# A change to a kernel

A Trainium2 kernel in Tile for eight cores. Each change is traced through the code before it is run; then its result is given, and at the end why.

## The reference

~~~python
import numpy as np
import jax
import jax.numpy as jnp
def _softmax(x, axis=-1):
    return jax.nn.softmax(x, axis=axis)
def _gelu(x):
    return jax.nn.gelu(x, approximate=True)
def _silu(x):
    return jax.nn.silu(x)
def _sigmoid(x):
    return jax.nn.sigmoid(x)
def _layernorm(x, axis=-1, eps=1e-05):
    m = jnp.mean(x, axis=axis, keepdims=True)
    v = jnp.var(x, axis=axis, keepdims=True)
    return (x - m) / jnp.sqrt(v + eps)
def _scatter_add(tgt, idx, src, axis=0):
    return tgt.at[idx].add(src)
def _segment_sum(src, seg, n):
    return jax.ops.segment_sum(src, seg, n)
kernel_name = 'mk_prb_d1_jaxref_r8_c8433b'
def setup_float32(seed: int=0):
    np.random.seed(seed)
    _w = jnp.asarray
    def _L0_attn_setup():
        import jax, jax.numpy as jnp
        import numpy as np
        import math
        B, SEQ, DIM, HEADS = (1, 256, 256, 8)
        L_INIT = 0.8 - 0.6 * math.exp(-0.3 * 1)
        EPS = 1e-06
        key = jax.random.key(0)
        ks = jax.random.split(key, 9)
        x = jax.random.normal(ks[0], (B, SEQ, DIM), jnp.float32)
        l_q1 = jax.random.normal(ks[1], (HEADS,), jnp.float32) * 0.1
        l_k1 = jax.random.normal(ks[2], (HEADS,), jnp.float32) * 0.1
        l_q2 = jax.random.normal(ks[3], (HEADS,), jnp.float32) * 0.1
        l_k2 = jax.random.normal(ks[4], (HEADS,), jnp.float32) * 0.1
        s = 1.0 / math.sqrt(DIM)
        wq = jax.random.normal(ks[5], (2 * DIM, DIM), jnp.float32) * s
        wk = jax.random.normal(ks[6], (2 * DIM, DIM), jnp.float32) * s
        wv = jax.random.normal(ks[7], (DIM, DIM), jnp.float32) * s
        wo = jax.random.normal(ks[8], (DIM, DIM), jnp.float32) * s
        return {'x': x, 'l_q1': l_q1, 'l_k1': l_k1, 'l_q2': l_q2, 'l_k2': l_k2, 'wq': wq, 'wk': wk, 'wv': wv, 'wo': wo}
    _L0_attn_in = _L0_attn_setup()
    def _L0_ffn_setup():
        import jax, jax.numpy as jnp
        import numpy as np
        TOP_K = 4
        key = jax.random.key(0)
        ks = jax.random.split(key, 8)
        B, S, D, E, H, HS = (2, 256, 256, 16, 128, 512)
        scaled = lambda k, shape, fan: jax.random.normal(k, shape, jnp.float32) * fan ** (-0.5)
        return {'x': jax.random.normal(ks[0], (B, S, D), jnp.float32), 'w_router': scaled(ks[1], (D, E), D), 'we1': scaled(ks[2], (E, D, H), D), 'we3': scaled(ks[3], (E, D, H), D), 'we2': scaled(ks[4], (E, H, D), H), 'ws1': scaled(ks[5], (D, HS), D), 'ws3': scaled(ks[6], (D, HS), D), 'ws2': scaled(ks[7], (HS, D), HS)}
    _L0_ffn_in = _L0_ffn_setup()
    _d = {'L0_attn_x': _L0_attn_in['x'], 'L0_attn_l_q1': _L0_attn_in['l_q1'], 'L0_attn_l_k1': _L0_attn_in['l_k1'], 'L0_attn_l_q2': _L0_attn_in['l_q2'], 'L0_attn_l_k2': _L0_attn_in['l_k2'], 'L0_attn_wq': _L0_attn_in['wq'], 'L0_attn_wk': _L0_attn_in['wk'], 'L0_attn_wv': _L0_attn_in['wv'], 'L0_attn_wo': _L0_attn_in['wo'], 'L0_ffn_w_router': _L0_ffn_in['w_router'], 'L0_ffn_we1': _L0_ffn_in['we1'], 'L0_ffn_we3': _L0_ffn_in['we3'], 'L0_ffn_we2': _L0_ffn_in['we2'], 'L0_ffn_ws1': _L0_ffn_in['ws1'], 'L0_ffn_ws3': _L0_ffn_in['ws3'], 'L0_ffn_ws2': _L0_ffn_in['ws2']}
    _x0 = _d['L0_attn_x']
    _d['L0_attn_x'] = jax.random.normal(jax.random.fold_in(jax.random.key(0), 1), (4, 1024, 256), dtype=_x0.dtype)
    del _x0
    return _d
def reference_float32(L0_attn_x, L0_attn_l_q1, L0_attn_l_k1, L0_attn_l_q2, L0_attn_l_k2, L0_attn_wq, L0_attn_wk, L0_attn_wv, L0_attn_wo, L0_ffn_w_router, L0_ffn_we1, L0_ffn_we3, L0_ffn_we2, L0_ffn_ws1, L0_ffn_ws3, L0_ffn_ws2):
    def _L0_attn_ref(x, l_q1, l_k1, l_q2, l_k2, wq, wk, wv, wo):
        import jax, jax.numpy as jnp
        import numpy as np
        import math
        B, SEQ, DIM, HEADS = (1, 256, 256, 8)
        L_INIT = 0.8 - 0.6 * math.exp(-0.3 * 1)
        EPS = 1e-06
        b, s, d = x.shape
        nh = HEADS
        lmbda = jnp.exp(jnp.sum(l_q1 * l_k1)) - jnp.exp(jnp.sum(l_q2 * l_k2)) + L_INIT
        q = jnp.einsum('bsd,od->bso', x, wq)
        k = jnp.einsum('bsd,od->bso', x, wk)
        v = jnp.einsum('bsd,od->bso', x, wv)
        def split_heads(t):
            return t.reshape(b, s, nh, -1).transpose(0, 2, 1, 3)
        q, k, v = map(split_heads, (q, k, v))
        def prep(t):
            dh = t.shape[-1] // 2
            t = t.reshape(b, nh, s, 2, dh)
            return t.transpose(0, 1, 3, 2, 4).reshape(b, nh * 2, s, dh)
        q, k = (prep(q), prep(k))
        dh = q.shape[-1]
        scores = jnp.einsum('bhqd,bhkd->bhqk', q, k) / math.sqrt(dh)
        causal = jnp.triu(jnp.full((s, s), -jnp.inf, dtype=scores.dtype), 1)
        attn = jax.nn.softmax((scores + causal[None, None]).astype(jnp.float32), axis=-1).astype(scores.dtype)
        attn = attn[:, :nh] - attn[:, nh:] * lmbda
        out = jnp.einsum('bhqk,bhkd->bhqd', attn, v)
        dv = out.shape[-1]
        o = out.reshape(b, nh, s, nh, dv // nh)
        o32 = o.astype(jnp.float32)
        o = (o32 * jax.lax.rsqrt(jnp.mean(o32 * o32, axis=-1, keepdims=True) + EPS)).astype(o.dtype)
        o = o.reshape(b, nh, s, dv) * (1.0 - L_INIT)
        o = o.transpose(0, 2, 1, 3).reshape(b, s, nh * dv)
        return jnp.einsum('bsd,od->bso', o, wo)
    def _L0_ffn_ref(x, w_router, we1, we3, we2, ws1, ws3, ws2):
        import jax, jax.numpy as jnp
        import numpy as np
        TOP_K = 4
        B, S, D = x.shape
        T = B * S
        E = w_router.shape[1]
        xt = x.reshape(T, D)
        probs = jax.nn.softmax(xt @ w_router, axis=-1)
        top_w, top_i = jax.lax.top_k(probs, TOP_K)
        top_w = top_w / jnp.sum(top_w, axis=-1, keepdims=True)
        cw = jnp.zeros((T, E), xt.dtype).at[jnp.arange(T)[:, None], top_i].add(top_w)
        g = jax.nn.silu(jnp.einsum('td,edh->teh', xt, we1)) * jnp.einsum('td,edh->teh', xt, we3)
        g = g * cw[:, :, None]
        moe_out = jnp.einsum('teh,ehd->td', g, we2)
        shared = jax.nn.silu(xt @ ws1) * (xt @ ws3) @ ws2
        k = TOP_K
        out = shared / (k + 1) + moe_out * (k / (k + 1))
        return out.reshape(B, S, D)
    x = L0_attn_x
    xn = _layernorm(x, axis=-1)
    x = x + _L0_attn_ref(xn, L0_attn_l_q1, L0_attn_l_k1, L0_attn_l_q2, L0_attn_l_k2, L0_attn_wq, L0_attn_wk, L0_attn_wv, L0_attn_wo) + _L0_ffn_ref(xn, L0_ffn_w_router, L0_ffn_we1, L0_ffn_we3, L0_ffn_we2, L0_ffn_ws1, L0_ffn_ws3, L0_ffn_ws2)
    return x
_drawn_inputs = setup_float32
def setup_float32(seed=0):
    import zlib
    import numpy as np
    out = dict(_drawn_inputs(seed))
    spreads = {}
    factors = {'L0_attn_l_k2': 8.0}
    for name, (base, spread) in spreads.items():
        noise = np.random.default_rng([zlib.crc32(name.encode()), seed]).standard_normal(out[name].shape)
        drawn = base * np.exp(spread * noise) if base else spread * noise
        out[name] = jnp.asarray(drawn.astype(out[name].dtype))
    for name, factor in factors.items():
        out[name] = (out[name] * factor).astype(out[name].dtype)
    return out
def setup_inputs():
    return {k: jnp.asarray(v).astype(jnp.bfloat16) for k, v in setup_float32(0).items()}
def reference(**inputs):
    out = reference_float32(**{k: v.astype(jnp.float32) for k, v in inputs.items()})
    return jax.tree.map(lambda v: v.astype(jnp.bfloat16), out)
~~~

## The kernel

This version passes the check below. Parts that the changes do not touch are left out, as marked.

~~~python
import math
import ml_dtypes
import numpy as np
import concourse.bass as bass
import concourse.tile as tile
from concourse import mybir
BF = mybir.dt.bfloat16
F32 = mybir.dt.float32
ALU = mybir.AluOpType
ACT = mybir.ActivationFunctionType
AX = mybir.AxisListType
PSUM = bass.MemoryType.PSUM
L_INIT = 0.8 - 0.6 * math.exp(-0.3 * 1)
def input_shard_spec():
    return {"L0_attn_x": (("core_a", "core_b"), None, None)}
def kernel(tc, ins, outs):
    nc = tc.nc
    out = outs[0]
    x = ins["L0_attn_x"]
    wq, wk, wv, wo = (ins["L0_attn_" + n] for n in ("wq", "wk", "wv", "wo"))
    w_r, we1, we3, we2, ws1, ws3, ws2 = (
        ins["L0_ffn_" + n] for n in ("w_router", "we1", "we3", "we2", "ws1", "ws3", "ws2")
# ... lines 23 to 27 left out
    with contextlib.ExitStack() as es:
        cst = es.enter_context(tc.tile_pool(name="cst", bufs=1))
        wrk = es.enter_context(tc.tile_pool(name="wrk", bufs=2))
        ps2 = es.enter_context(tc.tile_pool(name="ps2", bufs=2, space=PSUM))
        ps1 = es.enter_context(tc.tile_pool(name="ps1", bufs=1, space=PSUM))
        drm = es.enter_context(tc.tile_pool(name="drm", bufs=1, space=bass.MemoryType.DRAM))
        E_ = mybir.EngineType
        es.enter_context(
            tc.manual_schedule(engines={E_.PE, E_.Activation, E_.DVE, E_.Pool, E_.SP})
        )
        warm = cst.tile([128, 512], BF, name="warm")
        nc.vector.memset(warm[:], 1.0)
        x_all = cst.tile([128, 8, 256], BF, name="x_all")
        xv = x.rearrange("o (k p) d -> p (o k) d", p=128)
        ident = cst.tile([128, 128], BF, name="ident")
        w_sb = {n: cst.tile([128, k, 256], BF, name="w" + n) for n, k in (("k", 2), ("q", 2), ("v", 1))}
        w_sb["o"] = cst.tile([128, 2, 2, 128], BF, name="wo")
        x_own = cst.tile([128, 4, 256], BF, name="x_own")
        wr_sb = cst.tile([128, 2, 16], BF, name="wr_sb")
        lv = cst.tile([128, 4, 8], BF, name="lv")
        w1s = cst.tile([128, 2, 512], BF, name="w1s")
        w3s = cst.tile([128, 2, 512], BF, name="w3s")
        w1 = [cst.tile([128, 4, 2, 128], BF, name=f"w1_{g}") for g in range(4)]
        w3 = [cst.tile([128, 4, 2, 128], BF, name=f"w3_{g}") for g in range(4)]
        w2 = cst.tile([128, 20, 256], BF, name="w2")
# ... lines 53 to 60 left out
        sqd = cst.tile([128, 1], F32, name="sqd")
# ... lines 62 to 97 left out
        ones = cst.tile([128, 128], BF, name="ones")
        nc.gpsimd.memset(ones[:], 1.0)
        V = cst.tile([128, 8, 4, 33], BF, name="V")
        nc.gpsimd.memset(V[:, :, :, 32:33], 1.0)
        lp = cst.tile([128, 2, 8], F32, name="lp")
        epl = cst.tile([128, 1], F32, name="epl")
        nc.gpsimd.memset(epl[:], 1e-5)
        pw = ps1.tile([128, 512], F32, name="pw", tag="acc")
        for _ in range(7):
            nc.tensor.matmul(pw[:], lhsT=warm[:, 0:128], rhs=warm[:], start=True, stop=True)
        def tr_into(pt, srcs):
            for i, s in enumerate(srcs):
                nc.tensor.transpose(pt[:, i], s, ident[:])
        mv = cst.tile([128, 8, 2], F32, name="mv")
        rs = cst.tile([128, 8], F32, name="rs")
        nm = cst.tile([128, 8], F32, name="nm")
        nmr = cst.tile([128, 8], F32, name="nmr")
        xn = cst.tile([128, 8, 256], BF, name="xn")
        TG = ((0, 2), (2, 4), (4, 8))
        xnT = [cst.tile([128, 2, b1 - b0, 128], BF, name=f"xnT{b0}") for b0, b1 in TG]
        ve = cst.tile([128, 8], F32, name="ve")
        sd = cst.tile([128, 8], F32, name="sd")
        sts = cst.tile([128, 8, 6], F32, name="sts")
        def bn(i0, n):
            for i in range(i0, i0 + n):
                nc.vector.bn_stats(out=sts[:, i], in_=x_all[:, i])
                if i > i0:
                    nc.vector.bn_aggr(out=mv[:, i - 1], in_=sts[:, i - 1])
            nc.vector.bn_aggr(out=mv[:, i0 + n - 1], in_=sts[:, i0 + n - 1])
        def ln_a(b0, b1, root=True):
            hs = slice(b0, b1)
            nc.vector.tensor_scalar(out=ve[:, hs], in0=mv[:, hs, 1], scalar1=1e-5, scalar2=None, op0=ALU.add)
            if root:
                nc.scalar.activation(out=sd[:, hs], in_=ve[:, hs], func=ACT.Sqrt)
            nc.vector.tensor_scalar(out=nm[:, hs], in0=mv[:, hs, 0], scalar1=-1.0, scalar2=None, op0=ALU.mult)
        def ln_b(b0, b1):
            hs = slice(b0, b1)
            nc.vector.reciprocal(out=rs[:, hs], in_=sd[:, hs])
            nc.vector.tensor_tensor(out=nmr[:, hs], in0=nm[:, hs], in1=rs[:, hs], op=ALU.mult)
        sx = cst.tile([128, 4], F32, name="sx")
        ss = cst.tile([128, 4], F32, name="ss")
        jk = cst.tile([128, 256], BF, name="jk")
        def stat_sum():
            for i in range(4):
                nc.scalar.activation(out=jk[:], in_=x_all[:, 4 + i], func=ACT.Copy, accum_out=sx[:, i : i + 1])
            nc.gpsimd.tensor_scalar(out=nm[:, 4:8], in0=sx[:], scalar1=-1.0 / 256, scalar2=None, op0=ALU.mult)
        def stat_sq(i):
            nc.scalar.activation(
                out=jk[:], in_=x_all[:, 4 + i], func=ACT.Square, bias=nm[:, 4 + i : 5 + i],
                accum_out=ss[:, i : i + 1],
            )
        def xn_(i, eng):
            eng.tensor_scalar(
                out=xn[:, i], in0=x_all[:, i], scalar1=rs[:, i : i + 1], scalar2=nmr[:, i : i + 1],
                op0=ALU.mult, op1=ALU.add,
            )
        def xn_tr(t, tag):
            b0, b1 = TG[t]
            pt = ps1.tile([128, 2 * (b1 - b0), 128], BF, name="pxt", tag=tag, bufs=3 if tag == "h" else 1)
            tr_into(pt, [xn[:, i, c::2] for i in range(b0, b1) for c in range(2)])
            return lambda ev: ev(
                out=xnT[t][:].rearrange("p c k t -> p k c t"), in_=pt[:].rearrange("p (k c) t -> p k c t", c=2)
            )
# ... lines 161 to 176 left out
        wkT = cst.tile([128, 2, 2, 128], BF, name="wkT")
        wqT = cst.tile([128, 2, 2, 128], BF, name="wqT")
        wvT = cst.tile([128, 2, 128], BF, name="wvT")
        woT = cst.tile([128, 2, 2, 128], BF, name="woT")
        xn_tr(0, "h")(nc.vector.tensor_copy)
        pkt = ps2.tile([128, 2, 8, 128], BF, name="pkt", tag="S")
# ... lines 183 to 187 left out
        QT = cst.tile([128, 2, 1024], BF, name="QT")
        KT = cst.tile([128, 2, 1024], BF, name="KT")
        def proj(n, t, js, tag):
            dst, wT = (KT, wkT) if n == "k" else (QT, wqT)
            b0, b1 = TG[t]
            nt = (b1 - b0) * 128
            pk = ps1.tile([128, len(js), nt], F32, name="pk", tag=tag, bufs=3 if tag == "h" else 1)
            for j in js:
                for c in range(2):
                    nc.tensor.matmul(
                        pk[:, j - js[0]], lhsT=wT[:, c, j], rhs=xnT[t][:, c].rearrange("p k t -> p (k t)"),
                        start=(c == 0), stop=(c == 1),
                    )
            return lambda ev: ev(out=dst[:, js[0] : js[-1] + 1, b0 * 128 : b1 * 128], in_=pk[:])
        def proj_v(t, tag):
            b0, b1 = TG[t]
            pv = ps1.tile([128, b1 - b0, 128], F32, name="pv", tag=tag, bufs=3 if tag == "h" else 1)
            for i in range(b1 - b0):
                for c in range(2):
                    nc.tensor.matmul(pv[:, i], lhsT=xnT[t][:, c, i], rhs=wvT[:, c], start=(c == 0), stop=(c == 1))
            return lambda ev: ev(
                out=V[:, b0:b1, :, 0:32], in_=pv[:].rearrange("p i (h d) -> p i h d", d=32)
            )
# ... lines 211 to 216 left out
        xnO = [cst.tile([128, 2, 2, 128], BF, name=f"xnO{g}") for g in range(2)]
        def own(t):
            g, i0 = ((0, 0), (0, 1), (1, 0))[t]
            n = (1, 1, 2)[t]
            nc.vector.tensor_copy(
                out=xnO[g][:, :, i0 : i0 + n].unsqueeze(3),
                in_=xnT[t][:].rearrange("p c (i s) t -> p c i s t", s=2)[:, :, :, bass.ds(parv, 1), :],
            )
        G = [[cst.tile([128, 256], BF, name=f"G{e}_{g}") for g in range(2)] for e in range(20)]
        cwb = {(h, g): cst.tile([128, 8, 256], BF, name=f"cwb{h}_{g}") for g in range(2) for h in range(2)}
        def ffn_h(e, g, hp=None):
            if hp is None:
                hp = ps1.tile([128, 2, 256], F32, name="hp", tag="h", bufs=3)
            xo_ = xnO[g][:].rearrange("p c k t -> p c (k t)")
            for i, (w, ws) in enumerate(((w1, w1s), (w3, w3s))):
                for c in range(2):
                    lw = ws[:, c, e * 128 : e * 128 + 128] if e < 4 else w[(e - 4) // 4][:, (e - 4) % 4, c]
                    nc.tensor.matmul(hp[:, i], lhsT=lw, rhs=xo_[:, c], start=(c == 0), stop=(c == 1))
            return hp
        g0s = {}
        def ffn_act(e, g, hp, silu=False):
            th = wrk.tile([128, 256], BF, name="th", bufs=6)
            a = th if silu else wrk.tile([128, 256], BF, name="a", bufs=6)
            def s0():
                if silu:
                    nc.scalar.activation(out=th[:], in_=hp[:, 0], func=ACT.Silu)
                else:
                    nc.scalar.activation(out=th[:], in_=hp[:, 0], func=ACT.Tanh, scale=0.5)
            def s1():
                if not silu:
                    nc.vector.scalar_tensor_tensor(
                        out=a[:], in0=th[:], scalar=1.0, in1=hp[:, 0], op0=ALU.add, op1=ALU.mult
                    )
            def s2():
                if e < 4:
                    nc.vector.scalar_tensor_tensor(
                        out=G[e][g][:], in0=a[:], scalar=0.1, in1=hp[:, 1], op0=ALU.mult, op1=ALU.mult
                    )
                    return
                g0 = wrk.tile([128, 256], BF, name="g0", bufs=12)
                g0s[e, g] = g0
                if silu:
                    nc.vector.scalar_tensor_tensor(
                        out=g0[:], in0=a[:], scalar=2.0, in1=hp[:, 1], op0=ALU.mult, op1=ALU.mult
                    )
                else:
                    nc.vector.tensor_tensor(out=g0[:], in0=a[:], in1=hp[:, 1], op=ALU.mult)
            def s3():
                nc.gpsimd.tensor_tensor(
                    out=G[e][g][:], in0=g0s[e, g][:], in1=cwb[(e - 4) // 8, g][:, (e - 4) % 8],
                    op=ALU.mult,
                )
            return s0, s1, s2, s3
        cs = cst.tile([128, 16], F32, name="cs")
        lg = cst.tile([128, 4, 16], F32, name="lg")
        mx = cst.tile([128, 4, 8], F32, name="mx")
        msk = cst.tile([128, 4, 16], F32, name="msk")
        ex = cst.tile([128, 4, 16], F32, name="ex")
        den = cst.tile([128, 4], F32, name="den")
        rd = cst.tile([128, 4], F32, name="rd")
        cw = cst.tile([128, 4, 16], BF, name="cw")
        cwT = cst.tile([16, 512], BF, name="cwT")
        cwd = drm.tile([16, 512], BF, name="cwd")
        xoT = cst.tile([128, 2, 4, 128], BF, name="xoT")
        nmO = cst.tile([128, 2, 4], F32, name="nmO")
        ls = cst.tile([128, 2], F32, name="ls")
        le = cst.tile([128, 2], F32, name="le")
        nlam = cst.tile([128, 1], F32, name="nlam")
        def lam_a():
            for i in range(2):
                nc.vector.tensor_tensor(out=lp[:, i], in0=lv[:, 2 * i], in1=lv[:, 2 * i + 1], op=ALU.mult)
            nc.vector.tensor_reduce(out=ls[:], in_=lp[:], axis=AX.X, op=ALU.add)
        def lam_e():
            nc.scalar.activation(out=le[:], in_=ls[:], func=ACT.Exp)
        def lam_b():
            nc.vector.tensor_tensor(out=nlam[:], in0=le[:, 1:2], in1=le[:, 0:1], op=ALU.subtract)
            nc.vector.tensor_scalar(out=nlam[:], in0=nlam[:], scalar1=-L_INIT, scalar2=None, op0=ALU.add)
        def f_xotr():
            pto = ps1.tile([128, 8, 128], BF, name="pto", tag="h", bufs=3)
            tr_into(pto, [x_own[:, b, c::2] for c in range(2) for b in range(4)])
            return lambda: nc.vector.tensor_copy(out=xoT[:].rearrange("p c b t -> p (c b) t"), in_=pto[:])
        def f_logits():
            pl = ps1.tile([128, 5, 16], F32, name="pl", tag="h", bufs=3)
# ... lines 300 to 304 left out
            def ev():
                for t, sx in ((0, nm), (1, rs)):
                    nc.vector.tensor_copy(
                        out=nmO[:, t].unsqueeze(2),
                        in_=sx[:].rearrange("p (i s) -> p i s", s=2)[:, :, bass.ds(parv, 1)],
                    )
                nc.vector.tensor_copy(out=cs[:], in_=pl[:, 4])
                for b in range(4):
                    nc.vector.scalar_tensor_tensor(
                        out=lg[:, b], in0=cs[:], scalar=nmO[:, 0, b : b + 1], in1=pl[:, b], op0=ALU.mult, op1=ALU.add
                    )
# ... lines 316 to 337 left out
        def f_cwtr():
            pc = ps1.tile([16, 4, 128], BF, name="pc", tag="h", bufs=3)
            for b in range(4):
                nc.tensor.transpose(pc[:, b], cw[:, b], ident[:])
            def ev():
                nc.vector.tensor_copy(out=cwT[:], in_=pc[:].rearrange("e b t -> e (b t)"))
                nc.sync.dma_start(out=cwd[:], in_=cwT[:])
                for (h, g), t in cwb.items():
                    nc.sync.dma_start(
                        out=t[:],
                        in_=cwd[8 * h : 8 * h + 8, 256 * g : 256 * g + 256].unsqueeze(0).to_broadcast([128, 8, 256]),
                    )
            return ev
        def f_wotr():
            pt = ps1.tile([128, 4, 128], BF, name="ptwo", tag="h", bufs=3)
            tr_into(pt, [w_sb["o"][:, k, c] for k in range(2) for c in range(2)])
            return lambda: nc.vector.tensor_copy(out=woT[:].rearrange("p k c m -> p (k c) m"), in_=pt[:])
# ... lines 355 to 357 left out
        NR = len(rounds)
        P = {}
        SU = {}
        def s_round(r):
            U = [ps2.tile([128, 2, 512], F32, name="S", tag="S") for _ in range(2)]
            SU[r] = U
            for it, (qb, kb) in enumerate(rounds[r]):
                for c in range(2):
                    for rt in range(4):
                        nc.tensor.matmul(
                            U[rt // 2][:, rt % 2, (it * 2 + c) * 128 : (it * 2 + c + 1) * 128],
                            lhsT=KT[32 * rt : 32 * rt + 32, c, kb * 128 : kb * 128 + 128],
                            rhs=QT[32 * rt : 32 * rt + 32, c, qb * 128 : qb * 128 + 128],
                            start=True, stop=True,
                        )
        def exp_unit(r, u):
            Pt = wrk.tile([128, 2, 4, 128], BF, name=f"P{u}", bufs=5)
            P[r, u] = Pt
            nc.scalar.activation(
                out=Pt[:], in_=SU[r][u][:].rearrange("p i (c q) -> p i c q", q=128), func=ACT.Exp, scale=sc
            )
        def mask(r, u, it):
            Pt = P[r, u]
            nc.gpsimd.affine_select(
                out=Pt[:, :, 2 * it : 2 * it + 2], in_=Pt[:, :, 2 * it : 2 * it + 2],
                pattern=[[0, 2], [0, 2], [1, 128]], base=0, channel_multiplier=-1,
                compare_op=ALU.is_ge, fill=0.0,
            )
        accs = {}
        def pv_item(r, it):
            qb, kb = rounds[r][it]
            if kb == 0:
                accs[qb] = ps1.tile([128, 512], F32, name="acc", tag="acc")
            acc = accs[qb]
            for rt in range(4):
                for c in range(2):
                    s = 4 * c + rt
                    nc.tensor.matmul(
                        acc[:, 33 * s : 33 * s + 33], lhsT=P[r, rt // 2][:, rt % 2, 2 * it + c], rhs=V[:, kb, rt],
                        start=(kb == 0 and rt == 0 and c == 0), stop=(kb == qb), skip_group_check=True,
                    )
        o_all = cst.tile([128, 8, 128], F32, name="o_all")
        sq_all = cst.tile([128, 8, 128], F32, name="sq_all")
        o2_all = cst.tile([128, 8, 128], BF, name="o2_all")
        oT_own = {}
        oT_snd = {}
        rall = cst.tile([128, 8, 8], F32, name="rall")
        def post(qb):
            av = accs[qb][:, 0:264].rearrange("p (s d) -> p s d", d=33)
            r_ = rall[:, qb]
            r2 = wrk.tile([128, 4], F32, name="r2", bufs=3)
            a2 = wrk.tile([128, 2, 4, 32], F32, name="a2", bufs=3)
# ... lines 410 to 425 left out
        def rms(q0, q1):
# ... lines 427 to 429 left out
            ms = cst.tile([128, ng], F32, name=f"ms{q0}")
            y = cst.tile([128, ng], F32, name=f"y{q0}")
            yi = y[:].bitcast(mybir.dt.int32)
            t = cst.tile([128, ng], F32, name=f"t{q0}")
# ... lines 434 to 459 left out
        def otr(q0, q1):
            n = (q1 - q0) // 2
            pt = ps1.tile([128, n, 2, 128], BF, name="pto2", tag="h", bufs=3)
            tr_into(pt[:].rearrange("p n h t -> p (n h) t"), [o2_all[:, q] for q in range(q0, q1)])
            own_ = cst.tile([128, n, 128], BF, name=f"oTown{q0}")
# ... lines 465 to 469 left out
            def send():
                nc.vector.tensor_copy(
                    out=snd[:, 0 : n * 128].rearrange("p (n t) -> p n t", t=128).unsqueeze(2),
                    in_=pt[:, :, bass.ds(1 - parv, 1)],
                )
            def trig():
                cs_ = cc.sems[0 if q0 == 0 else 1]
                inc = cc.remote_dma_broadcast_einops(
                    ex_[:], snd[:], remote_sem=cs_, repeat="R p f -> S p R f",
                )
                cc.wait_inc(cs_, inc, acquire=[ex_[:]])
            def keep():
                nc.vector.tensor_copy(out=own_[:].unsqueeze(2), in_=pt[:, :, bass.ds(parv, 1)])
            return send, trig, keep
        exch = [cst.tile([128, 8, 384 if i == 0 else 129], BF, name=f"exch{i}") for i in range(2)]
        every = [cst.tile([128, 8, 256], BF, name=f"every{b}") for b in range(4)]
        snds = {0: cst.tile([128, 384], BF, name="snd0"), 6: cst.tile([128, 129], BF, name="snd6")}
        ypart = [[], []]
        ybase = [cst.tile([128, 2, 256], F32, name=f"ybase{g}") for g in range(2)]
        ycur = {}
        def f_ypart(g, e0, e1, first, last):
            def f():
                if first:
                    ycur[g] = ps1.tile([128, 2, 256], F32, name="yp", tag="h", bufs=3)
# ... lines 494 to 500 left out
                if last:
                    k = len(ypart[g])
                    sb = cst.tile([128, 2, 256], F32, name=f"yp{g}_{k}")
                    ypart[g].append(sb)
                    other = x_own[:, 2 * g : 2 * g + 2] if k == 0 else ybase[g][:]
                    def add():
                        nc.gpsimd.tensor_tensor(out=ybase[g][:], in0=sb[:], in1=other, op=ALU.add)
                    return (lambda: nc.scalar.copy(out=sb[:], in_=yp[:])), add
            return f
        ov = out.rearrange("n (i s p) d -> n p s i d", i=4, s=2)
        Yt = {}
        def y_mm(b, e0, e1, first):
            g, h = b // 2, b % 2
            if first:
                if g == 0:
                    Yt[b] = ps1.tile([128, 256], F32, name=f"Y{b}", tag="h", bufs=3)
                else:
                    if "y" not in Yt:
                        Yt["y"] = ps2.tile([128, 2, 512], F32, name="Yt", tag="S")
                    Yt[b] = Yt["y"][:, b - 2, 0:256]
            for e in range(e0, e1):
                nc.tensor.matmul(
                    Yt[b][:], lhsT=G[e][g][:, h * 128 : h * 128 + 128], rhs=w2[:, e],
                    start=(first and e == e0), stop=False, skip_group_check=True,
                )
        def wo_mm(b):
            for k in range(2):
                lh = oT_own[b] if k == 0 else oT_snd[b][:, bass.ds(peer, 1)].rearrange("p o t -> p (o t)")
                nc.tensor.matmul(
                    Yt[b][:], lhsT=lh, rhs=woT[:, k].rearrange("p c m -> p (c m)"),
                    start=False, stop=(k == 1), skip_group_check=True,
                )
        def store(b):
            g, h = b // 2, b % 2
            res = cst.tile([128, 256], BF, name=f"res{b}")
            def add():
                nc.vector.tensor_tensor(
                    out=res[:], in0=Yt[b][:], in1=ybase[0][:, h] if g == 0 else x_own[:, b], op=ALU.add
                )
            def trig():
                inc = cc.remote_dma_broadcast_einops(
                    every[b][:], res[:], remote_sem=cc.sems[4 + b], repeat="R p f -> S p R f"
                )
                cc.wait_inc(cc.sems[4 + b], inc, acquire=[every[b][:]])
                for n in range(2):
                    nc.sync.dma_start(out=ov[:, :, n, b].rearrange("n p d -> p n d"), in_=every[b][:, n::2])
            return add, trig
        ops = []
        class Op:
            def __init__(self, eng, dur, fn, deps=(), prio=5.0, take=None, free=None, ext=0.0, rel=0.0):
                self.eng, self.dur, self.fn, self.prio = eng, dur, fn, prio
                self.deps = [d for d in deps if d is not None]
                self.take, self.free, self.ext, self.rel = take, free or [], ext, rel
                self.end = None
                self.n = len(ops)
                ops.append(self)
        RING = {"h": 3, "acc": 1, "hx": 2}
        box = {}
        def put(key, f):
            def run():
                box[key] = f()
            return run
        def call(key, i, *a):
            return lambda: box[key][i](*a) if i is not None else box[key](*a)
        rS, rE, rM, rPV, rPost, rFirst = {}, {}, {}, {}, {}, {}
        def simple(key, pe, pe_dur, ev_eng, ev_dur, deps, prio):
            p = Op("PE", pe_dur, put(key, pe), deps, prio, take="h")
            e = Op(ev_eng, ev_dur, call(key, None, {"DVE": vcp, "ACT": acp}[ev_eng]), [p], 0.5, free=[p])
            return e
        xnop = [Op("Pool", 0.53, lambda i=i: xn_(i, nc.gpsimd), (), 2.0) for i in range(4, 8)]
        K1 = simple("k1", lambda: proj("k", 1, (0, 1), "h"), 0.55, "DVE", 0.6, (), 0.1)
        Q1 = simple("q1", lambda: proj("q", 1, (0, 1), "h"), 0.55, "DVE", 0.6, (), 0.2)
        V0 = simple("v0", lambda: proj_v(0, "h"), 0.3, "DVE", 0.33, (), 0.3)
        V1 = simple("v1", lambda: proj_v(1, "h"), 0.3, "DVE", 0.33, (), 0.4)
        X2 = simple("x2", lambda: xn_tr(2, "h"), 0.5, "DVE", 0.6, xnop, 1.4)
        K2 = [simple(f"k2{j}", lambda j=j: proj("k", 2, (j,), "h"), 0.53, "DVE", 0.6, [X2], 1.9) for j in range(2)]
        Q2 = [simple(f"q2{j}", lambda j=j: proj("q", 2, (j,), "h"), 0.53, "ACT", 0.48, [X2], 1.9) for j in range(2)]
        V2 = simple("v2", lambda: proj_v(2, "h"), 0.53, "ACT", 0.5, [X2], 1.95)
        own_ = [Op("DVE", 0.14, lambda: own(0), (), 1.0), Op("DVE", 0.14, lambda: own(1), (), 1.0),
                Op("DVE", 0.2, lambda: own(2), [X2], 1.3)]
        lm = Op("DVE", 0.3, lambda: lam_a(), (), 0.6)
        lm = Op("ACT", 0.1, lambda: lam_e(), [lm], 0.6)
        lm = Op("DVE", 0.25, lambda: lam_b(), [lm], 0.6)
        wo_p = Op("PE", 0.27, put("wot", f_wotr), (), 3.1, take="h", rel=11.6)
        wo_t = Op("DVE", 0.33, call("wot", None), [wo_p], 2.0, free=[wo_p])
        prevS = None
        for r in range(NR):
# ... lines 588 to 601 left out
            for it, (qb, kb) in enumerate(rounds[r]):
                dep = [rE[r, 0], rE[r, 1], V0, V1, lm] + [rM.get((r, u, it)) for u in range(2)]
                if kb >= 4:
                    dep.append(V2)
                if (r, it) != (0, 0):
                    dep.append(rPV[r, 0] if it else rPV[r - 1, 1])
                rPV[r, it] = p = Op(
                    "PE", 0.2, lambda r=r, it=it: pv_item(r, it), dep, 0.8, take="acc" if kb == 0 else None
                )
                if kb == 0:
                    first_pv = p
                if qb == kb:
                    last = p
                    ch = []
                    for k in range(6):
                        def go(qb=qb, k=k):
                            if k == 0:
                                box["post", qb] = post(qb)
                            next(box["post", qb])()
                        eng = "DVE" if k < 4 or qb == 7 else "Pool"
                        last = Op(
                            eng, (0.12, 0.13, 0.2, 0.2, 0.41, 0.41)[k] if qb < 7 else 0.2, go, [last], 0.2 if qb < 7 else 0.1,
                            free=[first_pv] if k == 3 else None,
                        )
                        if k == 0:
                            rFirst[qb] = last
                    rPost[qb] = last
        def chain_rms(q0, q1, prio):
            last = None
            n = q1 - q0
            durs = [0.06 + 0.135 * n] + [0.1 + 0.025 * n] * 9 + [0.06 + 0.135 * n]
            gen = []
            for k in range(11):
                def go(k=k):
                    if k == 0:
                        gen.extend(rms(q0, q1))
                    gen[k]()
                big = n > 2 and k == 10
                last = Op("Pool" if big else "DVE", 1.7 if big else durs[k], go, [last] if last else [rPost[q] for q in range(q0, q1)], prio)
            return last
        def chain_otr(q0, q1, rdep, prio, extra=()):
            n = q1 - q0
            key = ("otr", q0)
            p = Op("PE", 0.07 * n, put(key, lambda: otr(q0, q1)), rdep, prio, take="h")
            snd = Op("DVE", 0.09 * n / 2 + 0.05, call(key, 0), [p], 0.1)
            ex = Op("Pool", 0.25, call(key, 1), [snd, *extra], 0.0, ext=3.6 if q0 == 0 else 2.6)
            keep = Op("DVE", 0.09 * n / 2 + 0.05, call(key, 2), [p, snd], 0.1, free=[p])
            return [ex, keep]
        r05 = chain_rms(0, 6, 0.85)
        oex0 = chain_otr(0, 6, [r05], 0.7)
        r6 = chain_rms(6, 7, 0.85)
        r7 = chain_rms(7, 8, 0.1)
        LO, HI = 1e-20, 1e20
        gl = cst.tile([128, 64], F32, name="gl")
        gi = cst.tile([128, 64], F32, name="gi")
        rv = rall[:].rearrange("p a b -> p (a b)")
        gd = Op("DVE", 0.08, lambda: nc.vector.tensor_scalar(
            out=gl[:], in0=rv, scalar1=LO, scalar2=None, op0=ALU.is_ge), [rFirst[7]], 0.3)
        gd = Op("DVE", 0.08, lambda: nc.vector.scalar_tensor_tensor(
            out=gi[:], in0=rv, scalar=HI, in1=gl[:], op0=ALU.is_le, op1=ALU.mult), [gd], 0.3)
        gd = Op("DVE", 0.08, lambda: nc.vector.tensor_reduce(
            out=snds[6][:, 128:129], in_=gi[:], axis=AX.X, op=ALU.min), [gd], 0.3)
        oex1 = chain_otr(6, 8, [r6, r7], 0.1, [gd])
        xo = Op("PE", 0.5, put("xotr", f_xotr), (), 0.6, take="h")
        xo = Op("DVE", 0.6, call("xotr", None), [xo], 0.6, free=[xo])
        lgp = Op("PE", 0.25, put("lg", f_logits), [xo], 0.6, take="h")
        last = Op("DVE", 0.9, call("lg", None), [lgp], 0.6, free=[lgp])
        rops = list(router_ops())
        for f in rops:
            if isinstance(f, tuple):
                last = Op("ACT", 0.15, f[1], [last], 0.7)
            else:
                last = Op("DVE", 0.1, f, [last], 0.3)
        cwp = Op("PE", 0.27, put("cwt", f_cwtr), [last], 0.9, take="h")
        cwc = Op("DVE", 0.33, call("cwt", None), [cwp], 0.3, free=[cwp], ext=4.5)
        hc = [(e, 0) for e in range(4)] + [(e, 1) for e in range(4)]
        hc += [(e, 0) for e in range(4, 20)] + [(e, 1) for e in range(4, 20)]
        rG, seq_a = {}, []
        NSILU = 4
        lastE = [rE[NR - 1, 0], rE[NR - 1, 1]]
        tanhs, silus = [], 0
        for k, (e, g) in enumerate(hc):
            late = k >= len(hc) - NSILU
            key = ("f", e, g)
            def pe(e=e, g=g, late=late, k=k):
                hp = None
                if late and k % 2:
                    if "h" not in Yt:
                        Yt["h"] = ps2.tile([128, 2, 512], F32, name="Yh", tag="S")
                    hp = Yt["h"][:, k // 2 % 2].rearrange("p (i t) -> p i t", i=2)
                hp = ffn_h(e, g, hp)
                return ffn_act(e, g, hp, late)
            hx = late and k % 2
            h = Op("PE", 0.53, put(key, pe), ([own_[2]] if g else own_[:2]) + (lastE if hx else []), 3.0 + 0.01 * k,
                   take="hx" if hx else "h", rel=0.6 if e < 4 else 2.8 + 2.4 * ((e - 4) // 4))
            dep = [h] + ([seq_a[k - 6][0]] if k >= 6 else [])
            if late:
                t = Op("ACT", 0.27 if silus else 1.6, call(key, 0), dep + (tanhs + lastE if not silus else []), 1.1)
                silus += 1
                a_ = t
            else:
                t = Op("ACT", 0.27, call(key, 0), dep, 0.9)
                tanhs.append(t)
                a_ = Op("DVE", 0.335, call(key, 1), [t] + ([seq_a[k - 6][1]] if k >= 6 else []), 1.0)
            m = [seq_a[k - 12][2]] if k >= 20 else []
            g_ = Op("DVE", 0.335, call(key, 2), [a_] + m, 0.4, free=[h])
            if e >= 4:
                w = Op("Pool", 0.62, call(key, 3), [g_, cwc], 1.0)
            else:
                w = g_
            rG[e, g] = w
            seq_a.append((a_, g_, w))
        prev = p2 = None
        for e0, em, e1 in ((0, 4, 8), (8, 12, 15)):
            p1 = Op("PE", 1.06, f_ypart(0, e0, em, True, False), [rG[e, 0] for e in range(e0, em)] + [p2], 2.0, take="h")
            p2 = Op(
                "PE", 0.265 * (e1 - em), put(("y", e0), f_ypart(0, em, e1, False, True)),
                [p1] + [rG[e, 0] for e in range(em, e1)], 2.0,
            )
            ev = Op("ACT", 0.48, call(("y", e0), 0), [p2], 0.8, free=[p1])
            prev = Op("Pool", 1.15, call(("y", e0), 1), [ev, prev], 1.5)
        def chain_store(b, dep, prio):
            add, trig = store(b)
            a_ = Op("DVE", 0.335, add, dep, prio, free=[yh[b]] if b < 2 else None)
            return Op("Pool", 0.3, trig, [a_], 0.1)
        yh = {}
        for b in range(2):
            dep = [rG[e, 0] for e in range(15, 20)] + oex0 + [wo_t, prev]
            yh[b] = Op(
                "PE", 0.95, lambda b=b: (y_mm(b, 15, 20, True), wo_mm(b)), dep, 2.2, take="h"
            )
            chain_store(b, [yh[b]], 0.9)
        yl = {}
        for b in (2, 3):
            yl[b] = None
            for e0 in range(0, 20, 2):
                yl[b] = Op(
                    "PE", 0.27, lambda b=b, e0=e0: y_mm(b, e0, e0 + 2, e0 == 0),
                    [yl[b]] + lastE + [rG[e, 1] for e in range(e0, e0 + 2)], 4.0 + 0.2 * b,
                )
            w = Op("PE", 0.27, lambda b=b: wo_mm(b), [yl[b], wo_t] + (oex0 if b == 2 else oex1), 0.2)
            chain_store(b, [w], 0.3)
        ORDER = [
            6, 27, 3, 32, 7, 8, 28, 0, 33, 230, 9, 1, 10, 29, 231, 4, 2, 34, 11, 35,
            12, 5, 36, 232, 13, 45, 37, 233, 46, 14, 16, 15, 47, 48, 22, 234, 17, 18, 23, 235,
            49, 58, 38, 236, 39, 19, 20, 237, 40, 238, 59, 41, 239, 24, 44, 42, 240, 25, 50, 26,
            241, 257, 60, 51, 61, 52, 242, 249, 53, 43, 243, 54, 258, 244, 71, 62, 250, 259, 57, 21,
            63, 55, 251, 64, 72, 260, 253, 56, 252, 269, 65, 245, 254, 66, 246, 73, 261, 67, 255, 68,
            256, 270, 69, 76, 262, 271, 247, 70, 77, 263, 74, 75, 248, 264, 286, 78, 272, 79, 30, 281,
            31, 287, 80, 89, 288, 282, 265, 90, 283, 81, 289, 82, 284, 277, 266, 83, 91, 84, 316, 267,
            85, 268, 317, 94, 86, 278, 318, 437, 87, 95, 279, 285, 319, 280, 290, 296, 96, 291, 320, 297,
            99, 88, 292, 298, 92, 93, 100, 293, 97, 299, 98, 294, 321, 300, 101, 306, 295, 322, 112, 103,
            307, 323, 438, 113, 102, 308, 324, 309, 325, 311, 114, 104, 310, 273, 105, 439, 106, 117, 107, 274,
            341, 440, 108, 118, 275, 111, 115, 276, 116, 312, 109, 301, 119, 313, 110, 314, 302, 122, 315, 342,
            303, 120, 121, 123, 343, 336, 304, 344, 326, 305, 124, 331, 125, 327, 135, 126, 332, 328, 337, 345,
            333, 136, 127, 329, 334, 441, 330, 338, 137, 128, 335, 129, 339, 351, 130, 340, 131, 140, 352, 134,
            132, 138, 141, 353, 139, 133, 442, 354, 186, 355, 142, 371, 356, 372, 187, 443, 145, 188, 373, 143,
            357, 144, 444, 189, 146, 346, 358, 374, 190, 347, 366, 375, 359, 147, 191, 401, 360, 348, 192, 367,
            158, 149, 349, 402, 150, 368, 361, 159, 350, 403, 369, 148, 404, 362, 381, 160, 193, 370, 363, 151,
            386, 194, 405, 364, 382, 163, 195, 387, 365, 383, 376, 164, 152, 384, 196, 153, 388, 391, 377, 154,
            165, 389, 155, 396, 378, 156, 392, 379, 168, 385, 397, 393, 161, 162, 169, 398, 166, 380, 197, 394,
            399, 167, 395, 411, 170, 198, 200, 406, 199, 157, 412, 173, 400, 407, 413, 171, 172, 174, 408, 390,
            416, 414, 409, 421, 415, 175, 201, 202, 429, 176, 203, 204, 417, 464, 177, 205, 430, 465, 418, 422,
            178, 410, 431, 179, 419, 466, 432, 448, 180, 206, 181, 207, 420, 182, 423, 445, 183, 424, 223, 184,
            224, 467, 185, 225, 468, 212, 469, 446, 425, 213, 449, 447, 451, 214, 208, 450, 426, 215, 452, 209,
            216, 453, 210, 217, 454, 211, 455, 218, 427, 456, 219, 457, 428, 220, 458, 221, 433, 222, 459, 434,
            226, 470, 227, 471, 435, 228, 472, 229, 436, 460, 461, 473, 462, 463, 474, 475, 476,
        ]
        def slow(c2):
            def flat(t, dt=BF):
                return t[:].rearrange("p a b -> p (a b)").bitcast(dt) if dt != BF else t[:].rearrange("p a b -> p (a b)")
            sS, Pm = flat(cwb[0, 0], F32), flat(cwb[1, 0], F32)
            v01, v11 = flat(cwb[0, 1]), flat(cwb[1, 1])
            A, AT = v01[:, 0:1024], v01[:, 1024:2048]
            own_, snd, res = v11[:, 0:512], v11[:, 512:1024], v11[:, 1024:2048]
            ms, y, t = flat(w1s, F32)[:, 0:256], flat(w1s, F32)[:, 256:512], flat(w3s, F32)[:, 0:256]
            st_ = flat(w3s, F32)[:, 256:260]
            W = ps1.tile([128, 512], F32, name="gw", tag="h", bufs=3)
            Wb = W[:].bitcast(BF)
            for qb in range(8):
                nk = (qb + 1) * 128
                qs = slice(qb * 128, nk)
                for rt in range(4):
                    ph = slice(32 * rt, 32 * rt + 32)
                    for c in range(2):
                        for k0 in range(0, nk, 512):
                            k1 = min(nk, k0 + 512)
                            nc.tensor.matmul(
                                W[:, 0 : k1 - k0], lhsT=QT[ph, c, qs], rhs=KT[ph, c, k0:k1], start=True, stop=True
                            )
                            nc.vector.tensor_copy(out=sS[:, k0:k1], in_=W[:, 0 : k1 - k0])
                        nc.gpsimd.affine_select(
                            out=sS[:, qs], in_=sS[:, qs], pattern=[[-1, 128]], base=0, channel_multiplier=1,
                            compare_op=ALU.is_ge, fill=-3e38,
                        )
                        nc.vector.tensor_reduce(out=st_[:, 0:1], in_=sS[:, 0:nk], axis=AX.X, op=ALU.max)
                        nc.vector.tensor_scalar(
                            out=sS[:, 0:nk], in0=sS[:, 0:nk], scalar1=st_[:, 0:1], scalar2=None, op0=ALU.subtract
                        )
                        nc.scalar.activation(out=Pm[:, 0:nk], in_=sS[:, 0:nk], func=ACT.Exp, scale=sc)
                        nc.vector.tensor_reduce(out=st_[:, 1:2], in_=Pm[:, 0:nk], axis=AX.X, op=ALU.add)
                        nc.vector.reciprocal(out=st_[:, 2:3], in_=st_[:, 1:2])
                        if c == 0:
                            nc.vector.tensor_scalar(
                                out=A[:, 0:nk], in0=Pm[:, 0:nk], scalar1=st_[:, 2:3], scalar2=None, op0=ALU.mult
                            )
                        else:
                            nc.vector.tensor_tensor(out=st_[:, 3:4], in0=st_[:, 2:3], in1=nlam[:], op=ALU.mult)
                            nc.vector.scalar_tensor_tensor(
                                out=A[:, 0:nk], in0=Pm[:, 0:nk], scalar=st_[:, 3:4], in1=A[:, 0:nk],
                                op0=ALU.mult, op1=ALU.add,
                            )
                    for kb in range(qb + 1):
                        ks = slice(kb * 128, kb * 128 + 128)
                        nc.tensor.transpose(Wb[:, ks], A[:, ks], ident[:])
                    nc.vector.tensor_copy(out=AT[:, 0:nk], in_=Wb[:, 0:nk])
                    for kb in range(qb + 1):
                        nc.tensor.matmul(
                            W[:, 0:32], lhsT=AT[:, kb * 128 : kb * 128 + 128], rhs=V[:, kb, rt, 0:32],
                            start=(kb == 0), stop=(kb == qb),
                        )
                    nc.vector.tensor_copy(out=o_all[:, qb, 32 * rt : 32 * rt + 32], in_=W[:, 0:32])
                nc.vector.tensor_tensor(out=sq_all[:, qb], in0=o_all[:, qb], in1=o_all[:, qb], op=ALU.mult)
            o4 = o_all[:].rearrange("p h (g k) -> p (h g) k", k=4)
            nc.vector.tensor_reduce(
                out=ms, in_=sq_all[:].rearrange("p h (g k) -> p (h g) k", k=4), axis=AX.X, op=ALU.add
            )
            for f in newton(ms, y.bitcast(mybir.dt.int32), y, t):
                f()
            nc.vector.tensor_tensor(
                out=o2_all[:].rearrange("p h (g k) -> p (h g) k", k=4), in0=o4,
                in1=y.unsqueeze(2).to_broadcast([128, 256, 4]), op=ALU.mult,
            )
            tr_into(Wb.rearrange("p (q t) -> p q t", t=128), [o2_all[:, q] for q in range(8)])
            Wq = Wb.rearrange("p (n h t) -> p n h t", n=4, h=2)
            v4 = [v_.rearrange("p (n t) -> p n t", n=4) for v_ in (snd, own_)]
            nc.vector.tensor_copy(out=v4[0].unsqueeze(2), in_=Wq[:, :, bass.ds(1 - parv, 1)])
# ... lines 839 to 846 left out
            for b in range(4):
                g, h = b // 2, b % 2
                Yt[b] = W[:, 0:256]
                e0 = 15 if g == 0 else 0
                for e in range(e0, 20):
# ... lines 852 to 871 left out
        flag = cst.tile([1, 1], mybir.dt.int32, name="flag")
        cnt = cst.tile([1, 1], F32, name="cnt")
        with tc.collective(replica_groups=[list(range(8))], shared_outs=shared, sems=8) as cc:
            for k in ORDER:
                ops[k].fn()
            pf = ps1.tile([1, 8], F32, name="pf", tag="h", bufs=3)
# ... lines 878 to 880 left out
        bad = nc.values_load(
            flag[:], engines=(E_.PE, E_.Activation, E_.DVE, E_.Pool), min_val=0, max_val=1
        )
        with tc.If(bad > 0):
# ... lines 885 to 887 left out
~~~

## The check

Each version is built for the chip and then run in the instruction-level simulator with its race detector on. The run must end, and the outputs must be finite and agree with the reference within bounds. A version can fail by a data race, a semaphore race, a deadlock, NaN or inf, wrong values, a read of memory that it has not written, or a refusal by the build. The simulator fills memory that was never written with NaN and refuses most reads of bytes that still belong to an earlier tile. Tile gives a tile its slot at its first write; tiles of one tag take their slots in the order in which the code first writes them, while other ready work may be reordered; a deadlock over slots is found when the kernel is built.

## Change 1, to the kernel above

~~~diff
--- before.py
+++ after.py
@@ -677,7 +677,7 @@
         hc = [(e, 0) for e in range(4)] + [(e, 1) for e in range(4)]
         hc += [(e, 0) for e in range(4, 20)] + [(e, 1) for e in range(4, 20)]
         rG, seq_a = {}, []
-        NSILU = 4
+        NSILU = 8
         lastE = [rE[NR - 1, 0], rE[NR - 1, 1]]
         tanhs, silus = [], 0
         for k, (e, g) in enumerate(hc):
@@ -742,30 +742,30 @@
             w = Op("PE", 0.27, lambda b=b: wo_mm(b), [yl[b], wo_t] + (oex0 if b == 2 else oex1), 0.2)
             chain_store(b, [w], 0.3)
         ORDER = [
-            6, 27, 3, 32, 7, 8, 28, 0, 33, 230, 9, 1, 10, 29, 231, 4, 2, 34, 11, 35,
-            12, 5, 36, 232, 13, 45, 37, 233, 46, 14, 16, 15, 47, 48, 22, 234, 17, 18, 23, 235,
-            49, 58, 38, 236, 39, 19, 20, 237, 40, 238, 59, 41, 239, 24, 44, 42, 240, 25, 50, 26,
-            241, 257, 60, 51, 61, 52, 242, 249, 53, 43, 243, 54, 258, 244, 71, 62, 250, 259, 57, 21,
-            63, 55, 251, 64, 72, 260, 253, 56, 252, 269, 65, 245, 254, 66, 246, 73, 261, 67, 255, 68,
-            256, 270, 69, 76, 262, 271, 247, 70, 77, 263, 74, 75, 248, 264, 286, 78, 272, 79, 30, 281,
-            31, 287, 80, 89, 288, 282, 265, 90, 283, 81, 289, 82, 284, 277, 266, 83, 91, 84, 316, 267,
-            85, 268, 317, 94, 86, 278, 318, 437, 87, 95, 279, 285, 319, 280, 290, 296, 96, 291, 320, 297,
-            99, 88, 292, 298, 92, 93, 100, 293, 97, 299, 98, 294, 321, 300, 101, 306, 295, 322, 112, 103,
-            307, 323, 438, 113, 102, 308, 324, 309, 325, 311, 114, 104, 310, 273, 105, 439, 106, 117, 107, 274,
-            341, 440, 108, 118, 275, 111, 115, 276, 116, 312, 109, 301, 119, 313, 110, 314, 302, 122, 315, 342,
-            303, 120, 121, 123, 343, 336, 304, 344, 326, 305, 124, 331, 125, 327, 135, 126, 332, 328, 337, 345,
-            333, 136, 127, 329, 334, 441, 330, 338, 137, 128, 335, 129, 339, 351, 130, 340, 131, 140, 352, 134,
-            132, 138, 141, 353, 139, 133, 442, 354, 186, 355, 142, 371, 356, 372, 187, 443, 145, 188, 373, 143,
-            357, 144, 444, 189, 146, 346, 358, 374, 190, 347, 366, 375, 359, 147, 191, 401, 360, 348, 192, 367,
-            158, 149, 349, 402, 150, 368, 361, 159, 350, 403, 369, 148, 404, 362, 381, 160, 193, 370, 363, 151,
-            386, 194, 405, 364, 382, 163, 195, 387, 365, 383, 376, 164, 152, 384, 196, 153, 388, 391, 377, 154,
-            165, 389, 155, 396, 378, 156, 392, 379, 168, 385, 397, 393, 161, 162, 169, 398, 166, 380, 197, 394,
-            399, 167, 395, 411, 170, 198, 200, 406, 199, 157, 412, 173, 400, 407, 413, 171, 172, 174, 408, 390,
-            416, 414, 409, 421, 415, 175, 201, 202, 429, 176, 203, 204, 417, 464, 177, 205, 430, 465, 418, 422,
-            178, 410, 431, 179, 419, 466, 432, 448, 180, 206, 181, 207, 420, 182, 423, 445, 183, 424, 223, 184,
-            224, 467, 185, 225, 468, 212, 469, 446, 425, 213, 449, 447, 451, 214, 208, 450, 426, 215, 452, 209,
-            216, 453, 210, 217, 454, 211, 455, 218, 427, 456, 219, 457, 428, 220, 458, 221, 433, 222, 459, 434,
-            226, 470, 227, 471, 435, 228, 472, 229, 436, 460, 461, 473, 462, 463, 474, 475, 476,
+            10, 32, 11, 0, 8, 24, 33, 4, 27, 2, 9, 6, 1, 5, 28, 34, 230, 35, 7, 3,
+            231, 45, 36, 12, 25, 46, 29, 249, 13, 232, 47, 48, 37, 26, 20, 233, 250, 58, 49, 21,
+            251, 265, 59, 234, 252, 18, 38, 235, 236, 273, 266, 39, 237, 61, 60, 40, 267, 41, 268, 274,
+            44, 42, 238, 71, 19, 62, 275, 14, 239, 72, 276, 43, 50, 301, 15, 73, 16, 51, 240, 52,
+            269, 53, 17, 302, 76, 241, 270, 54, 30, 303, 77, 55, 57, 63, 31, 64, 56, 242, 271, 331,
+            78, 79, 243, 65, 244, 66, 245, 67, 332, 246, 272, 89, 80, 68, 247, 304, 90, 69, 74, 75,
+            333, 261, 70, 248, 91, 334, 81, 82, 296, 83, 84, 262, 94, 85, 297, 263, 286, 95, 298, 264,
+            299, 257, 287, 86, 96, 288, 316, 87, 289, 92, 88, 317, 99, 258, 318, 93, 291, 100, 259, 300,
+            319, 97, 98, 260, 292, 320, 321, 101, 293, 253, 102, 294, 322, 112, 103, 254, 323, 306, 113, 290,
+            255, 324, 335, 256, 277, 114, 325, 351, 295, 278, 117, 352, 279, 305, 118, 353, 280, 354, 281, 307,
+            119, 355, 308, 22, 309, 282, 122, 310, 23, 283, 341, 123, 284, 104, 326, 285, 105, 106, 311, 124,
+            107, 125, 108, 111, 109, 327, 135, 312, 126, 328, 115, 116, 136, 313, 120, 110, 329, 121, 127, 314,
+            336, 330, 342, 128, 137, 343, 356, 315, 129, 344, 337, 130, 140, 345, 357, 131, 346, 358, 141, 132,
+            338, 134, 138, 133, 359, 139, 347, 339, 366, 360, 142, 348, 376, 186, 340, 367, 145, 377, 349, 143,
+            144, 146, 187, 381, 350, 378, 188, 379, 147, 148, 189, 361, 368, 380, 190, 382, 369, 158, 362, 149,
+            383, 150, 433, 159, 191, 370, 384, 192, 385, 363, 160, 434, 193, 364, 194, 365, 163, 195, 435, 437,
+            196, 164, 151, 371, 165, 152, 153, 391, 436, 154, 372, 155, 168, 392, 373, 161, 162, 169, 156, 393,
+            166, 374, 167, 157, 438, 394, 375, 170, 201, 197, 202, 395, 203, 386, 439, 204, 198, 173, 205, 200,
+            387, 440, 171, 206, 172, 174, 388, 417, 207, 389, 409, 199, 208, 418, 390, 209, 175, 396, 419, 176,
+            210, 401, 211, 397, 177, 410, 421, 398, 402, 420, 411, 447, 178, 399, 179, 412, 429, 180, 400, 448,
+            223, 181, 422, 460, 224, 182, 461, 403, 441, 183, 404, 423, 184, 225, 424, 413, 185, 442, 444, 212,
+            414, 443, 213, 214, 415, 449, 445, 450, 416, 215, 451, 216, 452, 446, 217, 405, 218, 219, 462, 406,
+            220, 463, 221, 464, 430, 407, 465, 222, 425, 408, 431, 226, 432, 426, 453, 227, 454, 427, 228, 455,
+            229, 466, 428, 467, 468, 456, 457, 469, 458, 459, 470, 471, 472,
         ]
         def slow(c2):
             def flat(t, dt=BF):
~~~

### Trace

1. Hunks in order.
 - `NSILU = 4` becomes 8. This moves the threshold of `late = k >= len(hc) - NSILU`, and so touches the choice of `Yt["h"]` halves (PSUM, tag "S"), Silu against Tanh, the "th"/"a" tiles and the number of `Op` objects.
 - `ORDER` is replaced by a list ending at 472 instead of 476. It fixes the order in which the `fn` closures emit instructions, and so touches the slot order of every tag.

2. Late set. `hc` has 4+4+16+16 = 40 entries, so late was k = 36..39 and is now k = 32..39. Those are e = 12..19, g = 1. Entries with `late and k % 2` use `Yt["h"]`: before 37 and 39, now 33, 35, 37 and 39.

3. Halves. `hp = Yt["h"][:, k // 2 % 2]` gives 33 → 16%2 = 0, 35 → 17%2 = 1, 37 → 18%2 = 0, 39 → 19%2 = 1. Before, the two users had one half each. Now 33 shares half 0 with 37, and 35 shares half 1 with 39. Question: does `ORDER` keep the users of a half apart? Op numbers are needed.

4. Op numbers. A non-late entry with e < 4 makes 4 ops (h, t, a_, g_). With e >= 4 it makes 5 (plus w), and a late one makes 4 (h, t, g_, w), since `a_ = t`. Old total: 8·4 + 28·5 + 4·4 = 188 for the loop. Afterwards come 8 (ypart), 6 (yh and stores) and 2·13 (yl, w, stores), which is 40. 477 − 40 − 188 = 249, so k = 0 begins at 249. New loop: 32 + 24·5 + 8·4 = 184, and 249 + 184 + 40 = 473, matching a last index of 472.

5. New numbers of interest: k = 8 begins at 281, k = 31 is 396..400, k = 32 is 401..404, k = 33 is 405..408, k = 34 is 409..412, k = 35 is 413..416, k = 36 is 417..420, k = 37 is 421..424, k = 38 is 425..428, k = 39 is 429..432. Ypart starts at 433, yh at 441 and 444, yl at 447 and 460. A check on the numbering: 441 needs experts e = 15..19 of g = 0 (k = 19..23, up to 360), and 360 stands well before 441 in the list.

6. Half 0. The list reads `177, 410, 421, 398, 402`, then `181, 422, 460`, then `404, 423, 184, 225, 424, 413`. So k = 37 writes half 0 at 421, its Silu reads at 422, and its product reads at 423. k = 33 writes at 405, much later (`446, 217, 405, 218`). Half 0 is consumed before it is reused; this closes on 423 preceding 405.

7. Half 1. k = 39 writes at 429 (`179, 412, 429, 180`). k = 35 writes at 413, which follows 424. The readers of k = 39 are 430 (`221, 464, 430, 407`) and 431 (`408, 431, 226, 432`). The order on half 1 is therefore 429 write, 413 write, 414 read, 415 read, 430 read, 431 read. The write of k = 35 falls between the write of k = 39 and both reads of k = 39.

8. Does anything give 413 another buffer? `if "h" not in Yt` allocates only once, by 421, and `hp` is a view of the same tile for all four. `RING` has `"hx": 2`, and 413 follows 423, the op that frees one "hx" place. That place was half 0, while the index expression sends k = 35 to half 1. The count of two is respected, but the identity of the half is not.

9. Are the matmuls of 413 additive or replacing? In `ffn_h` each pair has `start=(c == 0)`, and the Trainium skill's PSUM page says a first matmul clears the written bits over the bank and overwrites. Both `hp[:, 0]` and `hp[:, 1]` (256 fp32 each, together one 2 KiB bank) are rewritten by expert e = 15's projections. The values of e = 19 are gone.

10. Does Tile's tracking object or restore them? It adds orderings from traced accesses: 413 follows 429 as a write after a write, and 430 follows 413 as a read after a write. The accesses are consistently ordered, the bytes are written and the tile is live. That is neither a race nor an unwritten read. The dependency tracker sees program order only, so 430 simply reads the newer data.

11. Effect. For k = 39, `s0` computes Silu of e = 15's gate projection, and `s2` multiplies by e = 15's `hp[:, 1]`. `s3` then scales by `cwb[(e - 4) // 8, g][:, (e - 4) % 8]`, the weights of e = 19, and y_mm uses `w2[:, 19]`. `G[19][1]` is finite but belongs to the wrong expert. It feeds blocks b = 2 and 3 on every core.

12. Size. e = 19 is router expert 15 of 16 with top 4, so roughly a quarter of the tokens in g = 1 select it. With weight near 0.25, factor 0.8 and a hidden product of order 0.6, replacing one independent hidden vector by another shifts those rows by roughly 0.1 to 0.2 rms, with larger peaks. That is far above bf16 rounding on outputs near 1.

13. Would a slot deadlock come first? "th" has `bufs=6`. The tail of first writes is 392, 387, 418, 397, 410, 402, 422, 414, 406, 430, 426. The write at 422 needs the tile of 387, whose last read is 388, listed earlier. 414 needs 418's (read at 419), 406 needs 397's (read at 398), 430 needs 410's (read at 411), and 426 needs 402's (read at 403). All of these readers precede their writers.

14. Tag "S". The first write of `Yh` is 421 and that of `Yt["y"]` is 447, each created inside its own op in that order. Both come after the last rounds' exponentials by the declared `lastE` dependencies, which the list was evidently made from. The lines that number the rounds are partly left out, so that placement is not counted exactly. No cycle shows in the printed lines.

15. Silu scaling. `scalar=2.0` with silu(h) equals (tanh(h/2)+1)·h, so more late entries keep the same scale. The operands are those of the existing late path: ScalarE reads PSUM, and VectorE's `scalar_tensor_tensor` takes one PSUM input. No operand is illegal. Silu at 418 alters the table set, which costs time only.

16. The guard path. The `bad` flag comes from `rall` through `gi`, thus from attention denominators only. It does not see `G[19][1]`, so `slow` is not entered to replace the values.

17. Ranking. The reuse of half 1 (429, 413, then 430 and 431) is fixed by program order and certain on every schedule. It leaves finite data of the wrong expert. No deadlock, race or refusal was found ahead of it. The forecast is wrong values, with residual doubt over how wide the bounds are.

Verdict before the run: it gives wrong values (chance of passing: 4 in 100).

### Result

The version gave wrong values.

~~~text
AssertionError: relative error 5.191116e-02 > 2e-2
assert 0.05191115530090531 < 0.02
~~~

## Trying a fix

Step 7 found it: 413 overwrites k = 39's half before 430 and 431 read it; the relative error 5.191116e-02 against 2e-2 fits. The repair must map halves by `ORDER` (421, 429, 413, 405): 39 keeps half 1 alone; 37, 35 and 33 take half 0 in turn.

~~~diff
--- before.py
+++ after.py
@@ -689,5 +689,5 @@
                     if "h" not in Yt:
                         Yt["h"] = ps2.tile([128, 2, 512], F32, name="Yh", tag="S")
-                    hp = Yt["h"][:, k // 2 % 2].rearrange("p (i t) -> p i t", i=2)
+                    hp = Yt["h"][:, k // 39].rearrange("p (i t) -> p i t", i=2)
                 hp = ffn_h(e, g, hp)
                 return ffn_act(e, g, hp, late)
~~~

The index gives 0 for k = 33, 35, 37 and 1 for 39. Half 0 is written at 421, 413 and 405; its last reads, 423 and 415, precede the next write, and 407 ends it. Half 1 is written at 429 and read at 430 and 431. Allocation, banks and slot order stay as they were, and all waits follow program order. A second wrong value behind the first remains possible, but the size of the error suits one swapped expert. Chance of passing: 93 in 100.

The patched version passed the check.

The run confirms that mapping by `k // 39` removes the wrong values under this `ORDER`; the patched version was not run on a chip. The patch cures the fault and gives up neither the eight late entries nor a line of the new list. Its index is chosen from this list: another emission order may need another mapping. The other place to mend is `ORDER`: 413 could move behind 431 together with its followers 414 to 416, with all four ahead of 454, which reads `G[15][1]`. That was not tried. The try guessed at no left-out line.

## Why change 1 failed

A fixed index into a shared tile is safe only if, in emission order, the last read of a half comes before its next write. `RING` has two "hx" places but does not say which half is free, and Tile's dependencies keep the emitted order without restoring replaced data. With `NSILU = 4` each half was used once. The emitted program itself overwrites the data, so a chip would read expert 15's projections too; this was not run on one.

The trace in hindsight. The forecast was right, and by the true cause: step 7 decided it, with step 9 showing replacement.

Step 13 is false by one place: "422 needs the tile of 387". With six slots, counting back six in its own sequence gives 392; 414 then reuses 387's, 406 418's, 430 397's and 426 410's. Their readers 393, 388, 419, 398 and 411 still come earlier, so its conclusion holds.

Step 12's "0.1 to 0.2 rms" is an estimate; the message confirms only that the bound was exceeded. Step 14 rested on left-out round numbering and step 16 partly on left-out flag lines. The result settles that neither a build deadlock nor a refusal came first, and the pass of the patched version shows no second fault behind the shared half.

To carry over. When a hand-fixed emission order changes along with the number of users of a shared PSUM tile, replay each half's writes and reads in that order. A ring count of two does not by itself protect data when the half comes from a fixed index.
